# A change to a kernel

A Trainium2 kernel in raw Bass. Each change is traced through the code before it is run; then its result is given, and at the end why.

## The inputs

From the reference program:

~~~python
kernel_name = 'mk_adj_preln_d1_adj_256_d006ec'
_drawn_inputs = setup_inputs
def setup_inputs(seed: int = 0):
    np.random.seed(seed)
    _w = jnp.asarray
    def _rec_inputs():
        import jax
        import jax.numpy as jnp
        _gk = jax.random.key(seed)
        x = -0.000929 + 1 * jax.random.normal(jax.random.fold_in(_gk, 1), (8192, 256), jnp.float32)
        _a = jax.random.bernoulli(jax.random.fold_in(_gk, 2), 0.00390625, (8192, 8192))
        _a = jnp.logical_or(_a, jnp.swapaxes(_a, -1, -2))
        _a = jnp.logical_or(_a, jnp.eye(8192, dtype=bool))
        _af = _a.astype(jnp.float32)
        _af = _af * jax.random.uniform(jax.random.fold_in(_gk, 3), (8192, 8192), jnp.float32, 0.05, 1)
        adj = _af
        return x, adj
    x, adj = _rec_inputs()
    def _L0_gnn_setup():
        import jax, jax.numpy as jnp
        import numpy as np
        N = 4096
        IN = 256
        H = 8
        D = 32
        ALPHA = 0.2
        key = jax.random.key(seed)
        ks = jax.random.split(key, 9)
        xav = lambda k, sh: jax.random.normal(k, sh, jnp.float32) * np.float32(np.sqrt(2.0 / (sh[0] + sh[-1])))
        return {'x': jax.random.normal(ks[0], (N, IN), jnp.float32), 'adj_matrix': jax.random.uniform(ks[1], (N, N), jnp.float32), 'W': xav(ks[2], (H * D, IN)), 'We': xav(ks[3], (H, 1)), 'be': jnp.zeros((H,), jnp.float32), 'a_src': xav(ks[4], (H, D)), 'a_dst': xav(ks[5], (H, D)), 'Wr': xav(ks[6], (H * D, IN)), 'br': jnp.zeros((H * D,), jnp.float32)}
    _L0_gnn_all = _L0_gnn_setup()
    _L0_gnn_in = {k: v for k, v in _L0_gnn_all.items() if k in ('W', 'We', 'be', 'a_src', 'a_dst', 'Wr', 'br', )}
    del _L0_gnn_all
    return {
        "x": x,
        "adj": adj,
        "L0_gnn_W": _L0_gnn_in["W"],
        "L0_gnn_We": _L0_gnn_in["We"],
        "L0_gnn_be": _L0_gnn_in["be"],
        "L0_gnn_a_src": _L0_gnn_in["a_src"],
        "L0_gnn_a_dst": _L0_gnn_in["a_dst"],
        "L0_gnn_Wr": _L0_gnn_in["Wr"],
        "L0_gnn_br": _L0_gnn_in["br"],
    }
def setup_inputs(seed=0):
    import zlib
    import numpy as np
    out = dict(_drawn_inputs(seed))
    spreads = {'L0_gnn_be': (0.0, 0.8), 'L0_gnn_br': (0.0, 0.1)}
    factors = {'L0_gnn_We': 4.996, 'L0_gnn_a_src': 3.188}
    for name, (base, spread) in spreads.items():
        noise = np.random.default_rng([zlib.crc32(name.encode()), seed]).standard_normal(out[name].shape)
        drawn = base * np.exp(spread * noise) if base else spread * noise
        out[name] = jnp.asarray(drawn.astype(out[name].dtype))
    for name, factor in factors.items():
        out[name] = (out[name] * factor).astype(out[name].dtype)
    return out
~~~

## The kernel

This version passes the check below. Parts that the changes do not touch are left out, as marked.

~~~python
import concourse.bass as bass
from concourse import mybir
from contextlib import ExitStack
F32 = mybir.dt.float32
BF16 = mybir.dt.bfloat16
I32 = mybir.dt.int32
ALU = mybir.AluOpType
ACT = mybir.ActivationFunctionType
AX = mybir.AxisListType
RMAX = bass.bass_isa.ReduceOp.max
P = 128
N, C = 8192, 256
H, D = 8, 32
CK = C // P
SLOPE = 0.2
RATIO = SLOPE / (1.0 - SLOPE)
EPS = 1e-5
T = N // P
XL = 8
IB = 1024
NIB = N // IB
NI = IB // P
JT = 2
JC = JT * P
NQ = N // JC
SLOTS = 4
RAW = 2
HALVES = 4 * JT
PR = 8
U = H
HW = D + 3
# ... lines 32 to 38 stand in the diff
    ctx = ExitStack()
    with ctx:
        def sb(name, shape, dt=F32):
            return ctx.enter_context(nc.sbuf_tensor(name, shape, dt))
# ... lines 43 to 48 stand in the diff
        pen = sb("pen", [P, NI, JC], BF16)
        adjT = sb("adjT", [P, 2, 2, JT, IB])
        ps = sb("ps", [P, PR, JT, IB])
        srow = sb("srow", [P, H, IB])
        table = sb("table", [P, SLOTS, JT, HX])
        resid = sb("resid", [P, NI, C])
# ... lines 55 to 60 stand in the diff
        eye = sb("eye", [P, P])
        zeros = sb("zeros", [P, 512], BF16)
        minus_eye = sb("minus_eye", [P, P])
        eye_bf = sb("eye_bf", [P, P], BF16)
        w_mag = sb("w_mag", [P, H])
        w_scale = sb("w_scale", [P, H])
        w_over = sb("w_over", [P, H])
        w_neg = sb("w_neg", [P, H], I32)
# ... lines 69 to 80 stand in the diff
        def part(n):
            used[0] += n
            assert used[0] <= H * IB
            return pool[:, used[0] - n:used[0]]
        wsb = part(2 * CK * C).rearrange("p (m o k) -> p m o k", m=2, o=CK)
        amat = part(CK * 2 * H).rearrange("p (o m) -> p o m", o=CK)
        acol = part(CK * 2).rearrange("p (o m) -> p o m", o=CK)
        wall = part(CK * (2 * C + 2 * H)).rearrange("p (k n) -> p k n", k=CK)
        br_all = part(C)
        w_all = part(H)
        w_abs = part(H)
        w_col = part(1)
        w_col_abs = part(1)
        w_col_mag = part(1)
        w_col_inv = part(1)
        w_col_over = part(1)
        stats = part(T * 6).rearrange("p (t s) -> p t s", s=6)
        mv = part(T * 2).rearrange("p (t s) -> p t s", s=2)
        rstd = part(T)
        nmr = part(T)
        xn = part(2 * C).rearrange("p (s c) -> p s c", s=2)
        xb = part(2 * C).rearrange("p (s c) -> p s c", s=2)
        hnT = part(2 * CK * P).rearrange("p (s k i) -> p s k i", s=2, k=CK)
# ... lines 104 to 109 stand in the diff
        NUM = [banks[0:HB], banks[HB:2 * HB]]
        DEN = banks[2 * HB:3 * HB]
        TB = banks[6:8]
        flip, projA, projB = banks[0:2], banks[2:4], banks[4:6]
# ... lines 114 to 119 stand in the diff
        x_here = [sem(f"x_here{g}") for g in range(XL)]
        amat_ready = sem("amat_ready")
        wsgn_step = sem("wsgn_step")
        wT_done = sem("wT_done")
# ... lines 124 to 131 left out
        flip_done = sem("flip_done")
        hnT_ready = sem("hnT_ready")
        proj_done = sem("proj_done")
        proj_read = sem("proj_read")
# ... lines 136 to 141 stand in the diff
        smax_spread = sem("smax_spread")
        shift_step = sem("shift_step")
        shift_ready = sem("shift_ready")
        adj_here = [sem(f"adj_here{s}") for s in range(RAW)]
# ... lines 146 to 149 left out
        kept = sem("kept")
        srow_here = [sem(f"srow_here{h}") for h in range(H)]
# ... lines 152 to 155 left out
        p_free = sem("p_free")
        sums_kept = sem("sums_kept")
        sums_turned = sem("sums_turned")
        rsum_ready = sem("rsum_ready")
# ... lines 160 to 166 stand in the diff
            sp.dma_start(wsb[:, 0], W.rearrange("(o p) k -> p o k", p=P)).then_inc(w_here, 16)
            sp.dma_start(wsb[:, 1], Wr.rearrange("(o p) k -> p o k", p=P)).then_inc(w_here, 16)
            sp.dma_start(acol[:, :, 0], a_dst.rearrange("(o g) d -> (g d) o", o=CK),
                         allow_slow_non_contiguous=True).then_inc(small_here, 16)
            sp.dma_start(acol[:, :, 1], a_src.rearrange("(o g) d -> (g d) o", o=CK),
                         allow_slow_non_contiguous=True).then_inc(small_here, 16)
            sp.dma_start(w_all[:, :], We.rearrange("h a -> a h").partition_broadcast(P)).then_inc(small_here, 16)
            sp.dma_start(w_col[0:H, :], We).then_inc(small_here, 16)
            sp.dma_start(be_all[:, :], be.partition_broadcast(P)).then_inc(small_here, 16)
            sp.dma_start(br_all[:, :], br.partition_broadcast(P)).then_inc(small_here, 16)
            for g in range(XL):
                n = T // XL
                sp.dma_start(xs[:, g * n:(g + 1) * n, :],
                             x[g * n * P:(g + 1) * n * P, :].rearrange("(t p) c -> p t c", p=P)).then_inc(x_here[g], 16)
            with sp.Fori(0, T // 2) as it:
                for k in range(2):
# ... lines 183 to 191 stand in the diff
                             .rearrange("(n p) j -> p n j", p=P)).then_inc(adj_here[s % RAW], 16)
            def load_table(jq, q, s):
                sp.wait_ge(step_free, q + 1)
                sp.dma_start(table[:, s], table_dram[bass.ds(jq * JC, JC), :]
                             .rearrange("(n p) c -> p n c", p=P)).then_inc(table_here[s], 16)
            with sp.Fori(0, NIB) as ib:
                with sp.Fori(0, NQ // SLOTS) as it:
                    for s in range(SLOTS):
                        load_adj(ib, it * SLOTS + s, ib * NQ + it * SLOTS + s, s)
                        load_table(it * SLOTS + s, ib * NQ + it * SLOTS + s, s)
            load_adj(0, 0, NIB * NQ, 0)
            sp.wait_ge(adj_here[0], (NIB * NQ // RAW + 1) * 16)
# ... lines 204 to 209 stand in the diff
            gp.memset(zeros[:, :], 0.0).then_inc(consts_ready, 1)
            gp.memset(minus_eye[:, :], 0.0).then_inc(eye_zero, 1)
# ... lines 212 to 217 stand in the diff
                                 pattern=[[-1, P]], channel_multiplier=1).then_inc(consts_ready, 1)
            for g in range(XL):
                gp.wait_ge(x_here[g], 16)
            gp.wait_ge(small_here, 16 * 6)
            with gp.Fori(0, T // 2) as it:
                for k in range(2):
                    t = it * 2 + k
                    gp.wait_ge(proj_read, t + 1)
                    gp.tensor_tensor(xb[:, k, :], xs[:, bass.ds(t, 1), :].rearrange("p a c -> p (a c)"),
# ... lines 227 to 234 stand in the diff
                nc.scalar.activation(wall[:, k, C + 2 * H:], flip[1][:, k * C:(k + 1) * C], ACT.Copy)
                nc.scalar.activation(wall[:, k, C:C + 2 * H], projA[0][:, k * 2 * H:(k + 1) * 2 * H],
                                     ACT.Copy).then_inc(wT_kept, 1)
            act.wait_ge(rstd_done, 1)
            nc.scalar.activation(rstd[:, :], nmr[:, :], ACT.Sqrt).then_inc(rstd_done, 1)
            act.wait_ge(norm_ready, 1)
            def normal(t, k):
                act.wait_ge(xn_free, t + 1)
                act.wait_ge(norm_ready, 1)
                if isinstance(t, int):
                    row, r, m = xs[:, t, :], rstd[:, t:t + 1], nmr[:, t:t + 1]
                else:
# ... lines 247 to 252 stand in the diff
                nc.scalar.activation(hnT[:, k], flip[k][:, 0:C].rearrange("p (k i) -> p k i", k=CK),
                                     ACT.Copy).then_inc(hnT_ready, 1)
            def factor(t, k):
                act.wait_ge(t_ready, t + 1)
                nc.scalar.activation(et[:, k, :], tt[:, k, :], ACT.Exp).then_inc(et_ready, 1)
            normal(0, 0)
            normal(1, 1)
            flipped(0, 0)
            with act.Fori(0, T // 2 - 1) as it:
                for k in range(2):
# ... lines 263 to 272 stand in the diff
                act.dma_start(srow[:, h:h + 1, :], ssrc_dram[h:h + 1, bass.ds(ib * IB, IB)].partition_broadcast(P))\
                   .then_inc(srow_here[h], 16)
# ... lines 275 to 282 stand in the diff
                load_srow(0, h)
            load_resid(0)
            act.wait_ge(shift_ready, 1)
            def keep(q, a, n):
                sign, j, half = n // (2 * JT), n // 2 % JT, n % 2
                act.wait_ge(tb_filled, q * HALVES + n + 1 + RAW * HALVES)
                nc.scalar.activation(adjT[:, a, sign, j, half * 512:half * 512 + 512], TB[n % 2][:, :],
                                     ACT.Copy).then_inc(kept, 1)
            def exp(q, h):
                act.wait_ge(sum_ready, q * U + h + 1)
                nc.scalar.activation(ps[:, h], ps[:, h], ACT.Exp, bias=shift[:, h:h + 1],
                                     scale=w_scale[:, h:h + 1]).then_inc(p_ready, 1)
            def keep_sums(ib):
                act.wait_ge(p_free, (ib + 1) * (NQ * U) + PR)
                for n, bank in enumerate(NUM[0] + NUM[1] + DEN):
                    ins = nc.scalar.activation(sums[:, n // HB, n % HB * 512:(n % HB + 1) * 512], bank[:, :],
                                               ACT.Copy)
                ins.then_inc(sums_kept, 1)
# ... lines 301 to 315 left out
            with act.Fori(0, NIB - 1) as ib:
                with act.Fori(1, last) as it:
                    group(ib, it)
                group(ib, last, end=True)
                group(ib + 1, 0, before=ib)
                store_result(ib)
                load_resid(ib + 1)
            with act.Fori(1, last) as it:
                group(NIB - 1, it)
# ... lines 325 to 330 stand in the diff
            dve.sem_inc(proj_read, 2)
# ... lines 332 to 340 stand in the diff
            for o in range(CK):
                for g in range(P // D):
                    for m in range(2):
                        h = o * (P // D) + g
                        ins = v.tensor_copy(amat[g * D:(g + 1) * D, o, m * H + h:m * H + h + 1],
                                            acol[g * D:(g + 1) * D, o, m:m + 1])
            ins.then_inc(amat_ready, 1)
            v.tensor_scalar(w_neg[:, :], w_all[:, :], 0.0, None, ALU.is_lt)
            v.scalar_tensor_tensor(w_col_abs[0:H, :], w_col[0:H, :], -1.0, w_col[0:H, :], ALU.mult, ALU.max)
            v.scalar_tensor_tensor(w_abs[:, :], w_all[:, :], -1.0, w_all[:, :], ALU.mult, ALU.max)\
# ... lines 351 to 353 left out
            v.tensor_scalar(w_mag[:, :], w_abs[:, :], TINY, None, ALU.max).then_inc(wsgn_step, 1)
# ... lines 355 to 357 left out
            v.reciprocal(w_abs[:, :], w_mag[:, :]).then_inc(wsgn_step, 1)
            dve.wait_ge(wsgn_step, 3)
            v.tensor_scalar(w_col_over[0:H, :], w_col_inv[0:H, :], -1.0, None, ALU.mult)
            v.tensor_scalar(w_over[:, :], w_abs[:, :], -1.0, None, ALU.mult).then_inc(wsgn_step, 1)
            dve.wait_ge(wsgn_step, 4)
            for t in range(T):
                if t % (T // XL) == 0:
                    dve.wait_ge(x_here[t // (T // XL)], 16)
                v.bn_stats(stats[:, t, :], xs[:, t, :]).then_inc(stat_done, 1)
            for t in range(T):
                dve.wait_ge(stat_done, t + 1)
                v.bn_aggr(mv[:, t, :], stats[:, t, :]).then_inc(aggr_done, 1)
            dve.wait_ge(aggr_done, T)
            v.tensor_scalar(nmr[:, :], mv[:, :, 1], EPS, None, ALU.add).then_inc(rstd_done, 1)
            dve.wait_ge(rstd_done, 2)
            v.reciprocal(rstd[:, :], rstd[:, :]).then_inc(rstd_done, 1)
            dve.wait_ge(rstd_done, 3)
            v.scalar_tensor_tensor(nmr[:, :], mv[:, :, 0], -1.0, rstd[:, :], ALU.mult, ALU.mult)\
             .then_inc(norm_ready, 1)
            def rest(t, k):
                dve.wait_ge(proj_done, t + 1)
# ... lines 379 to 384 stand in the diff
                dve.wait_ge(xb_ready, t + 1)
                v.tensor_tensor(rs[:, k, :], projB[k][:, 0:C], xb[:, k, :], ALU.add)
                dve.wait_ge(t_ready, t + 1)
                v.tensor_tensor(tab[:, k, H * HW:], tt[:, k, :], w_over[:, :], ALU.mult)
            def heads(t, k):
                dve.wait_ge(et_ready, t + 1)
                rows = tab[:, k, 0:H * HW].rearrange("p (h d) -> p h d", h=H)
                v.tensor_copy(rows[:, :, D + 1], et[:, k, :])
# ... lines 393 to 398 stand in the diff
            with dve.Fori(0, T // 2 - 1) as it:
                heads(it * 2, 0)
                rest(it * 2 + 1, 1)
                heads(it * 2 + 1, 1)
                rest(it * 2 + 2, 0)
            heads(T - 2, 0)
# ... lines 405 to 416 stand in the diff
            dve.wait_ge(shift_step, 3)
            v.tensor_scalar(shift[:, :], high[:, :], -1.0, None, ALU.mult).then_inc(shift_ready, 1)
            which = [v.value_load(w_neg[0:1, h:h + 1], min_val=0, max_val=1) for h in range(H)]
            def penalise(q, s):
                dve.wait_ge(adj_here[s % RAW], q * (16 // RAW) + 16 - (s % RAW) * (16 // RAW))
                if not (isinstance(q, int) and q == 0):
                    dve.wait_ge(tb_filled, q * HALVES + RAW * HALVES)
                v.tensor_scalar(pen[:, :, :], raw[:, s % RAW], 0.0, -BIG, ALU.is_le, ALU.mult).then_inc(pen_ready, 1)
            def signed(s, h):
                return adjT[:, s % 2, bass.ds(which[h], 1)].rearrange("p a j i -> p (a j) i")
            def maximum(q, s, h):
                dve.wait_ge(p_free, q * U + h + 1)
                for j in range(JT):
                    ins = v.scalar_tensor_tensor(
                        ps[:, h, j], srow[:, h, :], table[:, s, j, H * HW + h:H * HW + h + 1],
                        adjT[:, s % 2, bass.ds(which[h], 1), j, :].rearrange("p a i -> p (a i)"), ALU.add, ALU.max)
                ins.then_inc(max_ready, 1)
            def exponent(q, s, h):
                dve.wait_ge(max_ready, q * U + h + 1)
                v.scalar_tensor_tensor(ps[:, h], signed(s, h), RATIO, ps[:, h], ALU.mult, ALU.add)\
                 .then_inc(sum_ready, 1)
            def finish(ib):
                dve.wait_ge(sums_turned, ib + 1)
                dve.wait_ge(range_step, ib * 3 + 3)
                for b in range(HB):
                    n = NI // HB * H
                    den = DEN[b][:, :].rearrange("p (n g x) -> p n x g", n=NI // HB, g=G)[:, :, 0:H // G, :]
                    v.reciprocal(rsum[:, b * n:(b + 1) * n].rearrange("p (n r g) -> p n r g", r=H // G, g=G), den)\
                     .then_inc(rsum_ready, 1)
                dve.wait_ge(out_done, ib * 16 + 16)
                dve.wait_ge(rsum_ready, (ib + 1) * HB)
                for k, bank in enumerate(NUM[0] + NUM[1]):
                    rows = result[:, 2 * k:2 * k + 2, :].rearrange("p n (r g d) -> p (n r) g d", g=G, d=D)
                    acc = bank[:, :].rearrange("p (m g d) -> p m g d", g=G, d=D)
                    over = rsum[:, k * 2 * H:(k + 1) * 2 * H].rearrange("p (m g) -> p m g", g=G)
                    for g in (0, 2):
                        v.tensor_tensor(rows[:, :, g:g + 2, :], acc[:, :, g:g + 2, :],
                                        over[:, :, (g + 2) % G:(g + 2) % G + 2].unsqueeze(3)
                                        .to_broadcast([P, 4, 2, D]), ALU.mult).then_inc(scaled, 1)
                v.tensor_scalar(inlo[:, :], rsum[:, :], HI, None, ALU.is_le).then_inc(range_step, 1)
                dve.wait_ge(range_step, ib * 3 + 4)
                v.scalar_tensor_tensor(inrange[:, :], rsum[:, :], LO, inlo[:, :], ALU.is_ge, ALU.mult)\
                 .then_inc(range_step, 1)
                dve.wait_ge(range_step, ib * 3 + 5)
                v.tensor_tensor(fine[:, :], fine[:, :], inrange[:, :], ALU.mult).then_inc(range_step, 1)
                dve.wait_ge(scaled, (ib + 2) * 4 * HB)
                dve.wait_ge(resid_here, (ib + 1) * 16)
                v.tensor_tensor(result[:, :, :], result[:, :, :], resid[:, :, :], ALU.add).then_inc(result_ready, 1)
            def group(ib, it, start=False, first=False, finishing=None):
                for s in range(SLOTS):
                    q = ib * NQ + it * SLOTS + s
                    dve.wait_ge(table_here[s], q * (16 // SLOTS) + (16 - s * (16 // SLOTS)))
                    for h in range(H):
                        if h == 0:
                            dve.wait_ge(kept, (q + 2) * HALVES)
                        if first and s == 0:
                            dve.wait_ge(srow_here[h], ib * 16 + 16)
# ... lines 474 to 480 left out
                    if finishing is not None and s == 0:
                        finish(finishing)
            penalise(0, 0)
            group(0, 0, start=True, first=True)
            with dve.Fori(0, NIB - 1) as ib:
                with dve.Fori(1, NQ // SLOTS) as it:
                    group(ib, it)
                group(ib + 1, 0, first=True, finishing=ib)
            with dve.Fori(1, NQ // SLOTS) as it:
# ... lines 490 to 495 stand in the diff
            pe.sem_inc(xn_free, 2)
            pe.sem_inc(step_free, SLOTS - 1)
            pe.sem_inc(tb_filled, RAW * HALVES)
            pe.sem_inc(kept, HALVES)
            pe.sem_inc(p_free, PR)
# ... lines 501 to 508 left out
            for k in range(CK):
                for o in range(CK):
                    ins = mm(projA[0][:, k * 2 * H:(k + 1) * 2 * H], wsb[:, 0, o, k * P:(k + 1) * P],
                             amat[:, o, :], start=(o == 0), stop=(o == CK - 1))
            ins.then_inc(wT_done, 1)
            pe.wait_ge(wT_kept, CK)
            def flip_x(t, k):
                pe.wait_ge(xn_ready, t + 1)
                for c in range(CK):
                    ins = nc.tensor.transpose(flip[k][:, c * P:(c + 1) * P], xn[:, k, c * P:(c + 1) * P], eye[:, :])
                ins.then_inc(flip_done, 1)
            def project(t, k):
                pe.wait_ge(hnT_ready, t + 1)
                pe.sem_inc(xn_free, 1)
                pe.wait_ge(proj_read, t + 1)
# ... lines 524 to 529 left out
                for c in range(CK):
                    ins = mm(projB[k][0:H, C:C + P], wall[:, c, C + H:C + 2 * H], hnT[:, k, c, :],
                             start=(c == 0), stop=(c == CK - 1))
                ins.then_inc(proj_done, 1)
# ... lines 534 to 539 left out
            project(T - 2, 0)
            project(T - 1, 1)
            def flip_half(q, s, n):
                sign, j, half = n // (2 * JT), n // 2 % JT, n % 2
                pe.wait_ge(kept, q * HALVES + n + 7)
                bank = TB[n % 2]
                for c in range(4):
                    at = slice(c * P, (c + 1) * P)
                    mm(bank[:, at], pen[:, half * 4 + c, j * P:(j + 1) * P], eye_bf[:, :],
                       start=True, stop=False, skip_group_check=True)
# ... lines 550 to 563 stand in the diff
                        for h in range(H):
                            if h == 0:
                                pe.wait_ge(pen_ready, q + 2)
                            for n in range(2 * h, min(2 * h + 2, HALVES)):
                                flip_half(q + 1, s + 1, n)
                            if h % 2:
                                pe.wait_ge(p_ready, q * U + h + 1)
                                for j in range(JT):
                                    for b in range(HB):
                                        at = slice(b * 512, (b + 1) * 512)
                                        for m in (h - 1, h):
                                            g = m % G * D
                                            mm(NUM[m // G][b][g:g + D, :], table[:, s, j, m * HW:m * HW + D],
                                               ps[:, m, j, at], start=False, stop=False, skip_group_check=True)
                                        for m in (h - 1, h):
                                            g = (m + 2) % G * D
                                            c = m * HW + D + (1 - m // G)
                                            ins = mm(DEN[b][g:g + 2, :], table[:, s, j, c:c + 2],
                                                     ps[:, m, j, at], start=False, stop=False, skip_group_check=True)
                                ins.then_inc(p_free, 2)
# ... lines 584 to 599 stand in the diff
    import numpy as _np
    import concourse.bacc as _bacc
    from concourse import mybir as _mybir
    from concourse.bass_utils import run_bass_kernel_spmd as _run
    nc = _bacc.Bacc("TRN2", target_bir_lowering=False, num_devices=1)
    arrays, args = {}, []
    for name in _INS:
        a = _np.ascontiguousarray(inputs[name])
        arrays[f"in_{name}_dram"] = a
        args.append(nc.dram_tensor(f"in_{name}_dram", a.shape, _mybir.dt.from_np(a.dtype), kind="ExternalInput").ap())
# ... lines 610 to 615 left out
~~~

## The check

Each version is built for the chip and then run in the instruction-level simulator with its race detector on. The run must end, and the outputs must be finite and agree with the reference within bounds. A version can fail by a data race, a semaphore race, a deadlock, NaN or inf, wrong values, a read of memory that it has not written, or a refusal by the build. The simulator fills memory that was never written with NaN and refuses most reads of bytes that still belong to an earlier tile. The race detector takes semaphore waits and drains, with what follows from them, as order. Queue order serves between TensorE's matmuls and transposes, except in the row-tile case below; on another engine it does not order a compute instruction's write after an earlier compute instruction's read, whatever the distance. It also counts as data races, when nothing orders them, two engines on one PSUM bank and 32-partition quadrant, reads included; two matmuls from different row tiles of one tiling mode into one bank and quadrant; and two Pool instructions in which different Q7 cores both read or both write the same 16 partitions, the cores being counted from each operand's start partition. A wait on an engine's compute instruction covers its earlier compute instructions. Most reads of SBUF or PSUM bytes last written under another tensor's name are refused, padding included.

## Change 1, to the kernel above

~~~diff
--- before.py
+++ after.py
@@ -32,7 +32,8 @@
 HX = H * HW + H
 BIG = 2.0 ** 100
 TINY = 2.0 ** -70
-LO, HI = 1e-30, 1e25
+LO, HI = 1e-30, 1e18
+T_TOP, T_DEEP = 20.0, 80.0
 HB = IB // 512
 G = P // D
 def gat_layer(nc, x, adj, W, We, be, a_src, a_dst, Wr, br, out):
@@ -43,6 +44,7 @@
         def sem(name):
             return ctx.enter_context(nc.semaphore(name))
         table_dram = nc.dram_tensor("table_dram", [N, HX], F32).ap()
+        plain_dram = nc.dram_tensor("plain_dram", [N, C], F32).ap()
         resid_dram = nc.dram_tensor("resid_dram", [N, C], F32).ap()
         ssrc_dram = nc.dram_tensor("ssrc_dram", [H, N], F32).ap()
         raw = sb("raw", [P, RAW, NI, JC])
@@ -55,6 +57,11 @@
         result = sb("result", [P, NI, C])
         sums = sb("sums", [P, H // G + 1, IB])
         rsum = sb("rsum", [P, NI * H])
+        worst = sb("worst", [P, 1])
+        again = sb("again", [P, 1])
+        again_all = sb("again_all", [P, 1])
+        again_flag = sb("again_flag", [P, 1], I32)
+        unit_col = sb("unit_col", [P, 3])
         inlo = sb("inlo", [P, NI * H])
         inrange = sb("inrange", [P, NI * H])
         fine = sb("fine", [P, NI * H])
@@ -69,12 +76,17 @@
         be_all = sb("be_all", [P, H])
         tmax = sb("tmax", [P, H])
         smin = sb("smin", [P, H])
-        ends = sb("ends", [P, 2 * H])
-        ends_all = sb("ends_all", [P, 2 * H])
+        tmin = sb("tmin", [P, H])
+        ends = sb("ends", [P, 3 * H])
+        ends_all = sb("ends_all", [P, 3 * H])
         slope_t = sb("slope_t", [P, H])
         low = sb("low", [P, H])
         high = sb("high", [P, H])
         shift = sb("shift", [P, H])
+        rowmax = ps[:, 0:H // JT, :, :].rearrange("p s j i -> p (s j) i")
+        top = ps[:, H // JT:2 * H // JT, :, :].rearrange("p s j i -> p (s j) i")
+        plain = table[:, 1, :, :]
+        edge = resid[:, :, :].rearrange("p n c -> p (n c)").rearrange("p (j i) -> p j i", j=JT)
         xs = ps[:, :, :, :].rearrange("p s j i -> p (s j i)").rearrange("p (t c) -> p t c", c=C)
         pool = srow[:, :, :].rearrange("p h i -> p (h i)")
         used = [0]
@@ -104,6 +116,7 @@
         tt = part(2 * H).rearrange("p (s h) -> p s h", s=2)
         et = part(2 * H).rearrange("p (s h) -> p s h", s=2)
         tab = part(2 * HX).rearrange("p (s n) -> p s n", s=2)
+        hp = part(2 * C).rearrange("p (s c) -> p s c", s=2)
         rs = part(2 * C).rearrange("p (s c) -> p s c", s=2)
         ssT = part(2 * P).rearrange("p (s c) -> p s c", s=2)
         banks = [ctx.enter_context(nc.psum_tensor(f"bank{i}", [P, 512], F32)) for i in range(8)]
@@ -114,6 +127,7 @@
         consts_ready = sem("consts_ready")
         eye_zero = sem("eye_zero")
         amat_zero = sem("amat_zero")
+        unit_zero = sem("unit_zero")
         tab_zero = sem("tab_zero")
         w_here = sem("w_here")
         small_here = sem("small_here")
@@ -136,6 +150,8 @@
         t_ready = sem("t_ready")
         et_ready = sem("et_ready")
         tab_ready = sem("tab_ready")
+        hp_ready = sem("hp_ready")
+        hp_stored = sem("hp_stored")
         stored = sem("stored")
         smax_step = sem("smax_step")
         smax_ready = sem("smax_ready")
@@ -160,7 +176,33 @@
         scaled = sem("scaled")
         result_ready = sem("result_ready")
         range_step = sem("range_step")
+        fine_step = sem("fine_step")
         out_done = sem("out_done")
+        again_ready = sem("again_ready")
+        again_spread = sem("again_spread")
+        flag_ready = sem("flag_ready")
+        fast_done = sem("fast_done")
+        exact_adj = sem("exact_adj")
+        exact_table = sem("exact_table")
+        exact_plain = sem("exact_plain")
+        exact_used = sem("exact_used")
+        exact_pen = sem("exact_pen")
+        rowmax_step = sem("rowmax_step")
+        rowmax_ready = sem("rowmax_ready")
+        rowmax_spread = sem("rowmax_spread")
+        top_step = sem("top_step")
+        edge_step = sem("edge_step")
+        edge_ready = sem("edge_ready")
+        edge_p = sem("edge_p")
+        edge_free = sem("edge_free")
+        LAST = NIB * NQ + 1
+        def exact_count(ib, sweep, jq):
+            return ib * (2 * NQ) + sweep * NQ + jq
+        def if_again(eng, exact_pass):
+            eng.wait_ge(flag_ready, 1)
+            flag = eng.value_load(again_flag[0:1, 0:1], min_val=0, max_val=1)
+            with eng.If(flag == 1):
+                exact_pass()
         block = ctx.enter_context(nc.Block())
         @block.sync
         def _(sp):
@@ -183,9 +225,12 @@
                     t = it * 2 + k
                     sp.wait_ge(tab_ready, t + 1)
                     sp.dma_start(table_dram[bass.ds(t * P, P), :], tab[:, k, :]).then_inc(stored, 16)
+                    sp.wait_ge(hp_ready, t + 1)
+                    sp.dma_start(plain_dram[bass.ds(t * P, P), :], hp[:, k, :]).then_inc(hp_stored, 16)
                     sp.dma_start(resid_dram[bass.ds(t * P, P), :], rs[:, k, :]).then_inc(stored, 16)
                     sp.dma_start(ssrc_dram[:, bass.ds(t * P, P)], ssT[0:H, k, :]).then_inc(stored, 16)
             sp.wait_ge(stored, 16 * 3 * T + 16)
+            sp.wait_ge(hp_stored, 16 * T + 32)
             def load_adj(ib, jq, q, s):
                 sp.wait_ge(tb_filled, (q + 1) * HALVES)
                 sp.dma_start(raw[:, s % RAW], adj[bass.ds(ib * IB, IB), bass.ds(jq * JC, JC)]
@@ -204,6 +249,22 @@
             for h in range(H):
                 sp.wait_ge(srow_here[h], (NIB + 1) * 16)
             sp.wait_ge(out_done, 16 * NIB + 16)
+            sp.sem_inc(fast_done, 1)
+            def exact_pass():
+                sp.wait_ge(fast_done, 1)
+                sp.sem_inc(exact_used, 1)
+                with sp.Fori(0, NIB) as ib:
+                    with sp.Fori(0, 2) as sweep:
+                        with sp.Fori(0, NQ) as jq:
+                            sp.wait_ge(exact_used, (ib * 2 + sweep) * NQ + jq + 1)
+                            sp.dma_start(raw[:, 0], adj[bass.ds(ib * IB, IB), bass.ds(jq * JC, JC)]
+                                         .rearrange("(n p) j -> p n j", p=P)).then_inc(exact_adj, 16)
+                            sp.dma_start(table[:, 0], table_dram[bass.ds(jq * JC, JC), :]
+                                         .rearrange("(n p) c -> p n c", p=P)).then_inc(exact_table, 16)
+                            sp.dma_start(plain[:, :, 0:C], plain_dram[bass.ds(jq * JC, JC), :]
+                                         .rearrange("(n p) c -> p n c", p=P)).then_inc(exact_plain, 16)
+                sp.wait_ge(out_done, 16 * 2 * NIB + 16)
+            if_again(sp, exact_pass)
         @block.gpsimd
         def _(gp):
             gp.memset(eye[:, :], 0.0).then_inc(eye_zero, 1)
@@ -212,6 +273,9 @@
             gp.memset(eye_bf[:, :], 0.0).then_inc(eye_zero, 1)
             gp.memset(amat[:, :, :], 0.0).then_inc(amat_zero, 1)
             gp.memset(tab[:, :, :], 0.0).then_inc(tab_zero, 1)
+            gp.memset(unit_col[:, :], 0.0).then_inc(unit_zero, 1)
+            gp.wait_ge(unit_zero, 1)
+            gp.memset(unit_col[:, 1:2], 1.0).then_inc(unit_zero, 1)
             gp.wait_ge(eye_zero, 3)
             for m, one in ((eye, 1.0), (minus_eye, -1.0), (eye_bf, 1.0)):
                 gp.affine_select(out=m[:, :], in_=m[:, :], compare_op=ALU.not_equal, fill=one, base=0,
@@ -227,8 +291,19 @@
                                      br_all[:, :], ALU.add).then_inc(xb_ready, 1)
             gp.wait_ge(smax_ready, 1)
             gp.partition_all_reduce(ends_all[:, :], ends[:, :], P, RMAX).then_inc(smax_spread, 1)
+            gp.wait_ge(again_ready, 1)
+            gp.partition_all_reduce(again_all[:, :], again[:, :], P, RMAX).then_inc(again_spread, 1)
+            def exact_pass():
+                gp.wait_ge(fast_done, 1)
+                with gp.Fori(0, NIB) as ib:
+                    gp.wait_ge(rowmax_ready, ib + 1)
+                    gp.sem_inc(rowmax_spread, 1)
+                    for h in range(H):
+                        gp.partition_all_reduce(top[:, h, :], rowmax[:, h, :], P, RMAX).then_inc(rowmax_spread, 1)
+            if_again(gp, exact_pass)
         @block.scalar
         def _(act):
+            act.sem_inc(hp_stored, 32)
             act.wait_ge(wT_done, 1)
             for k in range(CK):
                 nc.scalar.activation(wall[:, k, 0:C], flip[0][:, k * C:(k + 1) * C], ACT.Copy)
@@ -247,6 +322,10 @@
                     row = xs[:, bass.ds(t, 1), :].rearrange("p a c -> p (a c)")
                     r, m = rstd[:, bass.ds(t, 1)], nmr[:, bass.ds(t, 1)]
                 nc.scalar.activation(xn[:, k, :], row, ACT.Relu, bias=m, scale=r).then_inc(xn_ready, 1)
+            def keep_h(t, k):
+                act.wait_ge(proj_done, t + 1)
+                act.wait_ge(hp_stored, 16 * t + 16)
+                nc.scalar.activation(hp[:, k, :], projA[k][:, 0:C], ACT.Copy).then_inc(hp_ready, 1)
             def flipped(t, k):
                 act.wait_ge(proj_read, t + 1)
                 act.wait_ge(flip_done, t + 1)
@@ -263,10 +342,14 @@
                     normal(it * 2 + k + 2, k)
                     flipped(it * 2 + k + 1, 1 - k)
                     factor(it * 2 + k, k)
+                    keep_h(it * 2 + k, k)
             flipped(T - 1, 1)
             factor(T - 2, 0)
+            keep_h(T - 2, 0)
             factor(T - 1, 1)
+            keep_h(T - 1, 1)
             act.wait_ge(stored, 16 * 3 * T + 16)
+            act.wait_ge(hp_stored, 16 * T + 32)
             act.wait_ge(xn_ready, T)
             act.wait_ge(xb_ready, T)
             def load_srow(ib, h):
@@ -275,8 +358,8 @@
             def load_resid(ib):
                 act.dma_start(resid[:, :, :], resid_dram[bass.ds(ib * IB, IB), :]
                               .rearrange("(n p) c -> p n c", p=P)).then_inc(resid_here, 16)
-            def store_result(ib):
-                act.wait_ge(result_ready, ib + 1)
+            def store_result(ib, before=0):
+                act.wait_ge(result_ready, ib + (before + 1))
                 act.dma_start(out[bass.ds(ib * IB, IB), :].rearrange("(n p) c -> p n c", p=P),
                               result[:, :, :]).then_inc(out_done, 16)
             for h in range(H):
@@ -325,6 +408,27 @@
             group(NIB - 1, last, end=True)
             keep_sums(NIB - 1)
             store_result(NIB - 1)
+            def exact_pass():
+                act.wait_ge(fast_done, 1)
+                with act.Fori(0, NIB) as ib:
+                    for h in range(H):
+                        act.wait_ge(srow_here[h], ib * 16 + (NIB + 1) * 16)
+                        load_srow(ib, h)
+                    with act.Fori(0, NQ) as jq:
+                        for n in range(HALVES):
+                            keep(exact_count(ib, 0, jq) + LAST, 0, n)
+                    with act.Fori(0, NQ) as jq:
+                        for n in range(HALVES):
+                            keep(exact_count(ib, 1, jq) + LAST, 0, n)
+                        for h in range(H):
+                            for j in range(JT):
+                                act.wait_ge(edge_ready, (ib * NQ + jq) * (U * JT) + h * JT + j + 1)
+                                nc.scalar.activation(edge[:, j, :], edge[:, j, :], ACT.Exp,
+                                                     scale=w_mag[:, h:h + 1]).then_inc(edge_p, 1)
+                    keep_sums(ib + NIB)
+                    load_resid(ib)
+                    store_result(ib, before=NIB)
+            if_again(act, exact_pass)
         @block.vector
         def _(dve):
             v = nc.vector
@@ -332,9 +436,9 @@
             dve.sem_inc(scaled, 4 * HB)
             dve.sem_inc(stored, 16)
             dve.sem_inc(out_done, 16)
-            dve.sem_inc(range_step, 3)
             v.memset(fine[:, :], 1.0)
             v.memset(tmax[:, :], -3.0e38)
+            v.memset(tmin[:, :], 3.0e38)
             v.memset(smin[:, :], 3.0e38).then_inc(smax_step, 1)
             dve.wait_ge(small_here, 16 * 6)
             dve.wait_ge(amat_zero, 1)
@@ -379,6 +483,7 @@
                 v.tensor_tensor(tt[:, k, :], projA[k][:, C:C + H], be_all[:, :], ALU.add).then_inc(t_ready, 1)
                 dve.wait_ge(smax_step, t + 1)
                 v.tensor_tensor(smin[:, :], projA[k][:, C + H:C + 2 * H], smin[:, :], ALU.min)
+                v.tensor_tensor(tmin[:, :], projA[k][:, C:C + H], tmin[:, :], ALU.min)
                 v.tensor_tensor(tmax[:, :], projA[k][:, C:C + H], tmax[:, :], ALU.max).then_inc(smax_step, 1)
                 dve.wait_ge(stored, 48 * t + 16)
                 v.tensor_scalar(ssT[0:H, k, :], projB[k][0:H, C:C + P], w_col_over[0:H, :], None, ALU.mult)
@@ -393,6 +498,7 @@
                 v.tensor_tensor(rows[:, :, 0:D], projA[k][:, 0:C].rearrange("p (h d) -> p h d", h=H),
                                 et[:, k, :].unsqueeze(2).to_broadcast([P, H, D]), ALU.mult).then_inc(tab_ready, 1)
                 dve.wait_ge(tab_ready, t + 1)
+                dve.wait_ge(hp_ready, t + 1)
                 dve.sem_inc(proj_read, 1)
             dve.wait_ge(tab_zero, 1)
             rest(0, 0)
@@ -405,12 +511,17 @@
             rest(T - 1, 1)
             heads(T - 1, 1)
             dve.wait_ge(smax_step, T + 1)
-            v.tensor_scalar(ends[:, H:], smin[:, :], -1.0, None, ALU.mult)
+            v.tensor_scalar(ends[:, H:2 * H], smin[:, :], -1.0, None, ALU.mult)
+            v.scalar_tensor_tensor(ends[:, 2 * H:], tmin[:, :], -1.0, be_all[:, :], ALU.mult, ALU.subtract)
             v.tensor_tensor(ends[:, 0:H], tmax[:, :], be_all[:, :], ALU.add).then_inc(smax_ready, 1)
             dve.wait_ge(smax_spread, 1)
             v.tensor_scalar(slope_t[:, :], ends_all[:, 0:H], SLOPE, None, ALU.mult).then_inc(shift_step, 1)
+            v.tensor_scalar(inlo[:, 0:H], ends_all[:, 0:H], T_TOP, None, ALU.is_le).then_inc(fine_step, 1)
+            dve.wait_ge(fine_step, 1)
+            v.scalar_tensor_tensor(fine[:, 0:H], ends_all[:, 2 * H:], T_DEEP, inlo[:, 0:H], ALU.is_le, ALU.mult)\
+             .then_inc(range_step, 3)
             dve.wait_ge(shift_step, 1)
-            v.scalar_tensor_tensor(low[:, :], ends_all[:, H:], 1.0 - SLOPE, slope_t[:, :], ALU.mult, ALU.add)\
+            v.scalar_tensor_tensor(low[:, :], ends_all[:, H:2 * H], 1.0 - SLOPE, slope_t[:, :], ALU.mult, ALU.add)\
              .then_inc(shift_step, 1)
             dve.wait_ge(shift_step, 2)
             v.tensor_tensor(high[:, :], low[:, :], ends_all[:, 0:H], ALU.max).then_inc(shift_step, 1)
@@ -490,6 +601,67 @@
                 group(NIB - 1, it)
             exponent(NIB * NQ - 1, SLOTS - 1, U - 1)
             finish(NIB - 1)
+            dve.wait_ge(range_step, NIB * 3 + 3)
+            v.tensor_reduce(worst[:, :], fine[:, :], AX.X, ALU.min).then_inc(fine_step, 1)
+            dve.wait_ge(fine_step, 2)
+            v.tensor_scalar(again[:, :], worst[:, :], 0.5, None, ALU.is_lt).then_inc(again_ready, 1)
+            dve.wait_ge(again_spread, 1)
+            v.tensor_copy(again_flag[:, :], again_all[:, :]).then_inc(flag_ready, 1)
+            def exact_pass():
+                dve.wait_ge(fast_done, 1)
+                def mask(n):
+                    dve.wait_ge(exact_adj, n * 16 + 16)
+                    v.tensor_scalar(pen[:, :, :], raw[:, 0], 0.0, -BIG, ALU.is_le, ALU.mult).then_inc(exact_pen, 1)
+                    dve.wait_ge(exact_table, n * 16 + 16)
+                    dve.wait_ge(exact_plain, n * 16 + 16)
+                    dve.wait_ge(kept, (n + (LAST + 2)) * HALVES)
+                def adj_of(h, j):
+                    return adjT[:, 0, bass.ds(which[h], 1), j, :].rearrange("p a i -> p (a i)")
+                def t_over(h, j):
+                    return table[:, 0, j, H * HW + h:H * HW + h + 1]
+                with dve.Fori(0, NIB) as ib:
+                    dve.wait_ge(result_ready, ib + NIB)
+                    v.memset(rowmax[:, :, :], -3.0e38).then_inc(rowmax_step, H)
+                    with dve.Fori(0, NQ) as jq:
+                        mask(exact_count(ib, 0, jq))
+                        for j in range(JT):
+                            for h in range(H):
+                                dve.wait_ge(rowmax_step, (ib * (NQ * JT + 1) + jq * JT) * H + j * H + h + 1)
+                                v.scalar_tensor_tensor(rowmax[:, h, :], adj_of(h, j), t_over(h, j), rowmax[:, h, :],
+                                                       ALU.subtract, ALU.max).then_inc(rowmax_step, 1)
+                        dve.wait_ge(rowmax_step, (ib * (NQ * JT + 1) + jq * JT) * H + (JT + 1) * H)
+                        dve.sem_inc(exact_used, 1)
+                    dve.sem_inc(rowmax_ready, 1)
+                    for h in range(H):
+                        dve.wait_ge(rowmax_spread, ib * (H + 1) + h + 2)
+                        dve.wait_ge(srow_here[h], ib * 16 + (NIB + 2) * 16)
+                        v.tensor_tensor(rowmax[:, h, :], top[:, h, :], srow[:, h, :], ALU.subtract).then_inc(top_step, 1)
+                        dve.wait_ge(top_step, ib * (3 * H + 1) + h * 3 + 1)
+                        v.scalar_tensor_tensor(rowmax[:, h, :], rowmax[:, h, :], SLOPE, rowmax[:, h, :],
+                                               ALU.mult, ALU.max).then_inc(top_step, 1)
+                        dve.wait_ge(top_step, ib * (3 * H + 1) + h * 3 + 2)
+                        v.scalar_tensor_tensor(top[:, h, :], top[:, h, :], -BIG / 2, rowmax[:, h, :],
+                                               ALU.is_gt, ALU.mult).then_inc(top_step, 1)
+                    dve.wait_ge(top_step, ib * (3 * H + 1) + 3 * H)
+                    dve.sem_inc(top_step, 1)
+                    with dve.Fori(0, NQ) as jq:
+                        mask(exact_count(ib, 1, jq))
+                        for h in range(H):
+                            for j in range(JT):
+                                u = (ib * NQ + jq) * (U * JT) + (h * JT + j)
+                                dve.wait_ge(edge_free, u + 1)
+                                v.scalar_tensor_tensor(edge[:, j, :], adj_of(h, j), t_over(h, j), srow[:, h, :],
+                                                       ALU.subtract, ALU.subtract).then_inc(edge_step, 1)
+                                dve.wait_ge(edge_step, u * 2 + 1)
+                                v.scalar_tensor_tensor(edge[:, j, :], edge[:, j, :], SLOPE, edge[:, j, :],
+                                                       ALU.mult, ALU.max).then_inc(edge_step, 1)
+                                dve.wait_ge(edge_step, u * 2 + 2)
+                                v.tensor_tensor(edge[:, j, :], edge[:, j, :], top[:, h, :], ALU.subtract)\
+                                 .then_inc(edge_ready, 1)
+                        dve.wait_ge(edge_free, (ib * NQ + jq) * (U * JT) + (U * JT + JT))
+                        dve.sem_inc(exact_used, 1)
+                    finish(ib + NIB)
+            if_again(dve, exact_pass)
         @block.tensor
         def _(pe):
             mm = nc.tensor.matmul
@@ -550,14 +722,27 @@
                     ins = mm(bank[:, at], raw[:, s % RAW, half * 4 + c, j * P:(j + 1) * P],
                              (minus_eye if sign else eye)[:, :], start=False, stop=True, skip_group_check=True)
                 ins.then_inc(tb_filled, 1)
+            def clear_sums(ib):
+                pe.wait_ge(scaled, (ib + 1) * 4 * HB)
+                for bank in NUM[0] + NUM[1] + DEN:
+                    mm(bank[:, :], zeros[:, 0:P], zeros[:, :], start=True, stop=False, skip_group_check=True)
+            def turn_sums(ib):
+                pe.wait_ge(sums_kept, ib + 1)
+                for n in range(NI):
+                    bank = (NUM[0] + NUM[1])[n // 2]
+                    for r in range(H // G):
+                        nc.tensor.transpose(bank[:, n % 2 * C + r * P:n % 2 * C + (r + 1) * P],
+                                            sums[:, r, n * P:(n + 1) * P], eye[:, :])
+                    b = n // (NI // HB)
+                    ins = nc.tensor.transpose(DEN[b][:, n % (NI // HB) * P:(n % (NI // HB) + 1) * P],
+                                              sums[:, H // G, n * P:(n + 1) * P], eye[:, :])
+                ins.then_inc(sums_turned, 1)
             pe.wait_ge(tab_ready, T)
             pe.wait_ge(pen_ready, 1)
             for n in range(HALVES):
                 flip_half(0, 0, n)
             with pe.Fori(0, NIB) as ib:
-                pe.wait_ge(scaled, (ib + 1) * 4 * HB)
-                for bank in NUM[0] + NUM[1] + DEN:
-                    mm(bank[:, :], zeros[:, 0:P], zeros[:, :], start=True, stop=False, skip_group_check=True)
+                clear_sums(ib)
                 with pe.Fori(0, NQ // SLOTS) as it:
                     for s in range(SLOTS):
                         q = ib * NQ + it * SLOTS + s
@@ -584,16 +769,37 @@
                             if h == 1:
                                 pe.wait_ge(p_free, q * U + PR)
                                 pe.sem_inc(step_free, 1)
-                pe.wait_ge(sums_kept, ib + 1)
-                for n in range(NI):
-                    bank = (NUM[0] + NUM[1])[n // 2]
-                    for r in range(H // G):
-                        nc.tensor.transpose(bank[:, n % 2 * C + r * P:n % 2 * C + (r + 1) * P],
-                                            sums[:, r, n * P:(n + 1) * P], eye[:, :])
-                    b = n // (NI // HB)
-                    ins = nc.tensor.transpose(DEN[b][:, n % (NI // HB) * P:(n % (NI // HB) + 1) * P],
-                                              sums[:, H // G, n * P:(n + 1) * P], eye[:, :])
-                ins.then_inc(sums_turned, 1)
+                turn_sums(ib)
+            def exact_pass():
+                pe.wait_ge(fast_done, 1)
+                pe.sem_inc(edge_free, JT)
+                with pe.Fori(0, NIB) as ib:
+                    clear_sums(ib + NIB)
+                    with pe.Fori(0, NQ) as jq:
+                        pe.wait_ge(exact_pen, exact_count(ib, 0, jq) + 1)
+                        for n in range(HALVES):
+                            flip_half(exact_count(ib, 0, jq) + LAST, 0, n)
+                    with pe.Fori(0, NQ) as jq:
+                        pe.wait_ge(exact_pen, exact_count(ib, 1, jq) + 1)
+                        for n in range(HALVES):
+                            flip_half(exact_count(ib, 1, jq) + LAST, 0, n)
+                        for m in range(H):
+                            for j in range(JT):
+                                pe.wait_ge(edge_p, (ib * NQ + jq) * (U * JT) + m * JT + j + 1)
+                                for b in range(HB):
+                                    at = slice(b * 512, (b + 1) * 512)
+                                    g = m % G * D
+                                    mm(NUM[m // G][b][g:g + D, :], plain[:, j, m * D:(m + 1) * D],
+                                       edge[:, j, at], start=False, stop=False, skip_group_check=True)
+                                    g = (m + 2) % G * D
+                                    c = 1 - m // G
+                                    ins = mm(DEN[b][g:g + 2, :], unit_col[:, c:c + 2],
+                                             edge[:, j, at], start=False, stop=False, skip_group_check=True)
+                                ins.then_inc(edge_free, 1)
+                            pe.wait_ge(edge_free, (ib * NQ + jq) * (U * JT) + m * JT + 2 * JT)
+                            pe.sem_inc(p_free, 1)
+                    turn_sums(ib + NIB)
+            if_again(pe, exact_pass)
 _INS = ['x', 'adj', 'L0_gnn_W', 'L0_gnn_We', 'L0_gnn_be', 'L0_gnn_a_src', 'L0_gnn_a_dst', 'L0_gnn_Wr', 'L0_gnn_br']
 _OUTS = [((N, C), 'float32')]
 def kernel(**inputs):
~~~

### Trace

1. Hunks in the diff's order.
- Constants: `HI` falls to 1e18; `T_TOP` and `T_DEEP` are new.
- DRAM: `plain_dram` [N, C].
- SBUF: `worst`, `again`, `again_all`, `again_flag`, `unit_col`, `tmin`. `ends` and `ends_all` widen to 3H. Views `rowmax` and `top` lie over `ps`, `plain` over `table`, `edge` over `resid`.
- Pool: `hp`, two slots of C, inside `srow`.
- Semaphores: `unit_zero`, `hp_ready`, `hp_stored`, `fine_step`, the `again`/flag group, `fast_done` and the `exact_*`, `rowmax_*`, `top_*`, `edge_*` groups. `if_again` branches on a flag.
- SP: stores `hp` to `plain_dram` per tile, waits for all of them, then the exact-pass loads.
- Pool engine: builds `unit_col`, a second all-reduce, exact pass.
- ACT: `sem_inc(hp_stored, 32)`, `keep_h` reading `projA[k]`, `store_result(before)`, exact pass.
- DVE: `sem_inc(range_step, 3)` goes; `tmin`, the `ends` third, `fine[:, 0:H]`, a `hp_ready` wait in `heads`, the flag, exact pass.
- PE: `clear_sums` and `turn_sums` become functions; exact pass.

2. Space in the pool. 8192 floats are allowed. wsb 1024, amat 32, acol 4, wall 1056, br 256, the small w columns 21, stats 384, mv 128, rstd and nmr 128, xn, xb and hnT 1536, tt and et 32, tab 576, hp 512, rs 512, ssT 256 make 6457. The assert in `part` holds. SBUF outside the pool grows by well under 1 KiB, so no sum is needed.

3. Removed increment. `dve.sem_inc(range_step, 3)` is replaced by `.then_inc(range_step, 3)` on the write of `fine[:, 0:H]`. `finish(0)` waits `range_step, 3`, and block ib later adds three, so `ib * 3 + 3` still counts right. The final `range_step >= NIB * 3 + 3` = 27 equals 3 + 24. The write of `fine[:, 0:H]` reads `inlo` behind `fine_step` 1. The initial memset of `fine` precedes `smax_step`, which is waited on. This closes.

4. `ends`. All three thirds are written before the last one's `smax_ready` increment; a wait on an engine's compute instruction covers its earlier compute instructions. `tmin` is first read by `rest(0)` after the memsets, and `smax_step >= t + 1` stands before each update. Tile 1's read of `tmin` is covered because `tmax` carries the increment after it. This is ordered.

5. `keep_h`, new on ACT:
`act.wait_ge(proj_done, t + 1)`, `act.wait_ge(hp_stored, 16 * t + 16)`, then `activation(hp[:, k, :], projA[k][:, 0:C], ACT.Copy)`. The source is bank 2 for k = 0 and bank 3 for k = 1, all 128 partitions. Question: does DVE touch that bank at the same time?
DVE reads `projA[k]` in `rest`: once into `tt` (increments `t_ready`), then for `smin`, `tmin` and `tmax`. It reads it again in `heads`: `v.tensor_tensor(rows[:, :, 0:D], projA[k][:, 0:C]..., et...)`.

6. Tile 0 by hand. ACT reaches `factor(0, 0)` in the first trip: it waits `t_ready` 1, writes `et[:, 0]` and increments `et_ready` to 1. The next ACT instruction group is `keep_h(0, 0)`. Its `proj_done` 1 was already met, since `rest(0)` itself waited for it. Its `hp_stored` wait of 16 is met by ACT's own 32. Nothing else holds it.
DVE meanwhile, after `t_ready` 1, runs the three min/max reads of bank 2. In `heads(0, 0)` it passes `et_ready` 1 and reads bank 2 for the 256-column multiply. The added `dve.wait_ge(hp_ready, t + 1)` comes after that multiply, just before `sem_inc(proj_read, 1)`.

7. Could that late wait be the closing line? It orders PE's later overwrite of `projA[k]` after the ACT read, through `proj_read`. It does not order the DVE multiply against ACT: the multiply is issued before the wait. In the other direction `keep_h` waits on nothing DVE posts after `t_ready`: neither `smax_step` nor `tab_ready`. So the ACT read of bank 2 and the DVE reads of bank 2 are unordered both ways. The Trainium skill's PSUM page states that ScalarE-read with VectorE-read on one bank and quadrant raises `PSUM_COLLISION` and corrupts readers; the check counts it, reads included.

8. Middle trip, tile 30, k = 0: `factor(30)` then `keep_h(30)` on ACT; `heads(30)` on DVE behind `et_ready` 31. The same pair sits on bank 2. Last, tile 63: `factor(T - 1, 1)`, `keep_h(T - 1, 1)` against `heads(T - 1, 1)` on bank 3. Every tile has it.

9. `hp_stored` counting. Start 32; store t adds 16. `keep_h(1)` waits 32, so store 0 need not have landed before store 1 is issued. `stored` covers only the table, resid and ssrc DMAs. `keep_h(2)` waits 48, with stores 0 and 1 possibly both in flight on one semaphore. The Trainium skill's DMA page says completions are not FIFO per issuing engine and that such a shared count can pass early. Then `hp[:, 0]` may be rewritten while store 0 still reads it, and the wait can be met by the wrong increments. This is a second fault, at tile 2.

10. The tail. `flag_ready` is posted once after `again_spread`; all five engines read the flag behind it. Whether the exact pass runs depends on `rsum` over the data, which is not computed here. `unit_col` is ordered by `unit_zero` 1. PE's `clear_sums`/`turn_sums` keep the same waits as the inlined text. Apart from `unit_col`, nothing here comes before tile 0.

11. Weighing. The unordered ACT and DVE reads of one PSUM bank appear already at tile 0 and on every tile, whatever the flag. The shared-semaphore fault needs tile 2 and is met later. A data-race report, as a PSUM bank conflict between `keep_h` and `heads` or the min/max reads in `rest`, is expected first.

Verdict before the run: it fails with a data race (chance of passing: 4 in 100).

### Result

The version failed with a data race.

~~~text
PsumBankConflict: PSUM bank conflict (core 0): Activation READ(bank2) and the earlier DVE READ(bank2) both use PSUM bank 2, partitions 0-31, and nothing orders them: the earlier instruction is DVE instruction #165 and engine Activation is only synchronized with DVE instructions through #162.
Prior Instruction I-2532 : DVE TensorTensor out=[dt.float32@tmax_set:[[8, 128], [1, 8]]] in=[dt.float32@bank2_set+256:[[512, 128], [1, 8]], dt.float32@tmax_set:[[8, 128], [1, 8]]] op=AluOpType.max  update:S[smax_step]++1
Current Instruction I-466 : ACT Activation wait:S[hp_stored]>=R[Activation_tmp_463] out=[dt.float32@srow_set+5177:[[8192, 128], [1, 256]]] in=[dt.float32@bank2_set:[[512, 128], [1, 256]], 0, 1, 0] func=ActivationFunctionType.Copy  update:S[hp_ready]++1
~~~

## Trying a fix

Steps 5 to 7 found this: ACT I-466 is `keep_h` reading bank 2; DVE I-2532, #165, is the `tmax` update; ACT is synchronized through #162. Waiting on `tab_ready` covers every DVE read. Step 9's early `hp_stored` count is also mended.

~~~diff
--- before.py
+++ after.py
@@ -325,5 +325,6 @@
             def keep_h(t, k):
                 act.wait_ge(proj_done, t + 1)
-                act.wait_ge(hp_stored, 16 * t + 16)
+                act.wait_ge(tab_ready, t + 1)
+                act.wait_ge(hp_stored, 16 * t + 32)
                 nc.scalar.activation(hp[:, k, :], projA[k][:, 0:C], ACT.Copy).then_inc(hp_ready, 1)
             def flipped(t, k):
~~~

`tab_ready` t + 1 follows the multiply in `heads(t)`, and `proj_read` still waits for `hp_ready`, so neither engine overlaps the other on the bank. No cycle appears: `heads(t)` needs only `et_ready` from `factor(t)`, issued before `keep_h(t)`. Counting 32 plus 16 per earlier store leaves no uncounted store in flight. The main risk is a later fault, in the flag or the exact pass. Chance of passing: 71 in 100.

The patched version passed the check.

The run confirms that the patched version passes in the simulator; it was not run on a chip. `act.wait_ge(tab_ready, t + 1)` cures the conflict. The count `16 * t + 32` was not tested alone and is likely unneeded. "needs only `et_ready`" holds for the multiply in `heads(t)`; afterwards `heads(t)` also waits for `tab_ready` and `hp_ready`.

## Why change 1 failed

Two engines on one PSUM bank and quadrant need an order even when both only read: the check counts reads, and the Trainium skill's PSUM page reports that ScalarE-read with VectorE-read raises `PSUM_COLLISION` and returns wrong data. On a chip the values read may be wrong whenever the reads overlap. Before the change only DVE read `projA[k]` during the tile loop, so no such pair existed there.

The trace in hindsight. The trace's verdict was right. Steps 5 to 7 decided it, and they hold. The pool total of 6457 recounts, and the parts before `hp` sum to 5177, the offset in the message.

Step 9 is wrong to call the `hp_stored` count a second fault. It overlooked `dve.wait_ge(stored, 48 * t + 16)` in `rest`. Store 1 is issued only after `tab_ready` 2, so after `rest(1)` has waited for all of tile 0's `stored` DMAs. The `resid_dram` store among them is issued after store 0 from the same engine, also over 128 partitions. By the DMA page its increments land only after the earlier writes of each DMA engine, so stores 0 and 1 should not be in flight together (inferred, not run on a chip). The increments that the old count did not need then come after those that it did.

Step 11 repeats that second fault. The try took step 9 over, so its new count mends what was likely sound. Step 10 makes the exact pass depend on `rsum` alone, but `fine[:, 0:H]` also takes in `ends_all` against `T_TOP` and `T_DEEP`. Whether the exact pass runs stayed open.

To carry over. When a change adds a second engine that accesses a PSUM bank, list every access of the first engine to the same bank and quadrants, reads included, and check that each is ordered before or after the new one. A wait placed behind those reads guards only what comes later.
